# Four-layer graph network with hypergraph and attention layers, pipelined over graphs

A Trainium2 kernel in raw Bass, and a series of changes to it. Each change is traced through the code, then its result is given.

The kernel runs four layers on a stream of graphs: a projected aggregation, a hypergraph convolution, a second aggregation and an attention layer, each followed by a normalization. Every engine but SyncE runs the same software pipeline: eight unrolled steps, a loop of eight steps per trip, and drain steps, with each stage handling the graph that lies a lag, set through the `LAG_` constants, behind the step. SyncE loads and stores groups of four graphs; TensorE multiplies into eight named PSUM banks; ScalarE evacuates banks and evaluates exponentials; VectorE does residuals, scales and scores; GpSimd does reciprocal square roots and side sums. Pipeline buffers are rings of two graphs, two groups or eight slots. Counting semaphores, mostly one per product, order the engines: `made` waits until a graph's product exists, and `freed` waits until the ring slot's earlier graph has been consumed.

## The inputs

The reference program's inputs, by name, type and shape:

~~~text
x: float32 [64, 128, 256]
adj: float32 [64, 128, 128]
L0_gnn_W: float32 [256, 512]
L1_gnn_W1: float32 [512, 256]
L1_gnn_b1: float32 [512]
L1_gnn_gamma: float32 [512]
L1_gnn_beta: float32 [512]
L1_gnn_W2: float32 [256, 512]
L1_gnn_b2: float32 [256]
L2_gnn_W: float32 [256, 256]
L2_gnn_b: float32 [256]
L3_gnn_W: float32 [256, 256]
L3_gnn_a: float32 [512, 1]
~~~

## The kernel

This version passes the check below.

~~~python
from contextlib import ExitStack
import concourse.bass as bass
from concourse import mybir
ALU = mybir.AluOpType
ACT = mybir.ActivationFunctionType
AX = mybir.AxisListType
F32 = mybir.dt.float32
F32R = mybir.dt.float32r
EPS_DEG = 1e-6
EPS_LN = 1e-5
ALPHA = 0.2
NEG_INF = -9000000000000000.0
TINY = 1.1754944e-38
LOWEST = -3.0e38
GROUP = 4
UNROLL = 8
LAG_PREP = 0
LAG_ADJ = 2
LAG_L0 = 4
LAG_L1A = 4
LAG_L1B = 5
LAG_L2 = 6
LAG_L3 = 7
def build(nc, x, x_t, adj, adj_t, edge_w, ident, w0_t, w1_t, b1, gamma, beta, w2_t, b2, w_l2, b_l2,
          w_l3, w_l3_t, attn, out):
    G, P, _, F = x.shape
    GRAPHS = G * GROUP
    KT = F // P
    H = w1_t.shape[2]
    HT = H // P
    DRAIN = LAG_L3
    with ExitStack() as ctx:
        def sb(name, shape, dt=F32):
            return ctx.enter_context(nc.sbuf_tensor(name, shape, dt))
        def bank(name):
            return ctx.enter_context(nc.psum_tensor(name, [P, 512], F32))
        def sem(name):
            return ctx.enter_context(nc.semaphore(name))
        identity = sb("identity", [P, P])
        w0_raw = sb("w0_raw", [P, KT, 2 * F])
        w0_hi = sb("w0_hi", [P, KT, 2 * F], F32R)
        w0_lo = sb("w0_lo", [P, KT, 2 * F], F32R)
        w1_raw = sb("w1_raw", [P, KT, H])
        w1_hi = sb("w1_hi", [P, KT, H], F32R)
        w1_lo = sb("w1_lo", [P, KT, H], F32R)
        w2_raw = sb("w2_raw", [P, HT, F])
        w2_gamma = sb("w2_gamma", [P, HT, F])
        wl2 = sb("wl2", [P, KT, F])
        wl3 = sb("wl3", [P, KT, F])
        wl3_t = sb("wl3_t", [P, KT, F])
        b1_row = sb("b1_row", [P, H])
        b2_row = sb("b2_row", [P, F])
        bl2_row = sb("bl2_row", [P, F])
        gamma_col = sb("gamma_col", [P, HT])
        beta_col = sb("beta_col", [P, HT])
        attn_col = sb("attn_col", [P, 2 * KT])
        w2_beta_row = sb("w2_beta_row", [P, F])
        wa_row = sb("wa_row", [P, 2, F])
        eps_col = sb("eps_col", [P, 1])
        minus_half = sb("minus_half", [P, 1])
        edge_w_sb = sb("edge_w_sb", [P, GRAPHS])
        x_in = sb("x_in", [P, 2, GROUP, F])
        xt_in = sb("xt_in", [P, 2, GROUP, KT, P])
        a_in = sb("a_in", [P, 2, GROUP, P])
        at_in = sb("at_in", [P, 2, GROUP, P])
        out_st = sb("out_st", [P, 2, GROUP, F])
        deg = sb("deg", [P, 2, GROUP])
        deg_max = sb("deg_max", [P, 2, GROUP])
        deg_inv = sb("deg_inv", [P, 2, GROUP])
        deg_raw_inv = sb("deg_raw_inv", [P, 2, GROUP])
        deg_ratio = sb("deg_ratio", [P, 2, GROUP])
        a_norm = sb("a_norm", [P, 2, GROUP, P])
        h_t = sb("h_t", [P, 2, GROUP, P])
        edge_n = sb("edge_n", [P, 2, GROUP])
        edge_n1 = sb("edge_n1", [P, 2, GROUP])
        edge_inv = sb("edge_inv", [P, 2, GROUP])
        s_rhs = sb("s_rhs", [P, 2, GROUP, P + 2])
        mask = sb("mask", [P, 2, GROUP, P])
        penalty = sb("penalty", [P, 2, GROUP, P])
        adj_sb = sb("adj_sb", [P, 8, 2 * P + 2])
        dn_max = sb("dn_max", [P, 8])
        dn_rec = sb("dn_rec", [P, 8])
        dn = sb("dn", [P, 8])
        dn_rowsum = sb("dn_rowsum", [P, 8])
        xt_hi = sb("xt_hi", [P, 2, KT, P], F32R)
        xt_lo = sb("xt_lo", [P, 2, KT, P], F32R)
        pb_sb = sb("pb_sb", [P, 2, F])
        y0 = sb("y0", [P, 2, F])
        x1 = sb("x1", [P, 2, F])
        z_hi = sb("z_hi", [P, 2, KT * P], F32R)
        z_lo = sb("z_lo", [P, 2, KT * P], F32R)
        u = sb("u", [P, 2, H])
        h = sb("h", [P, 2, H])
        hn = sb("hn", [P, 2, H])
        sh_t = sb("sh_t", [P, 2, HT * P])
        base_a = sb("base_a", [P, 2, F])
        base_b = sb("base_b", [P, 2, F])
        base_c = sb("base_c", [P, 2, F])
        base = sb("base", [P, 2, F])
        y1 = sb("y1", [P, 2, F])
        x2 = sb("x2", [P, 2, F])
        x2_b = sb("x2_b", [P, 2, F])
        ax_t = sb("ax_t", [P, 2, KT * P])
        y2 = sb("y2", [P, 2, F])
        x3 = sb("x3", [P, 2, F])
        x3_m1 = sb("x3_m1", [P, 2, F])
        junk = sb("junk", [P, 2, 2, F])
        wh = sb("wh", [P, 2, 2])
        z_att = sb("z_att", [P, 2, P])
        e_att = sb("e_att", [P, 2, P])
        em_att = sb("em_att", [P, 2, P])
        m_att = sb("m_att", [P, 2])
        nm_att = sb("nm_att", [P, 2])
        p_att = sb("p_att", [P, 2, P])
        sum_att = sb("sum_att", [P, 2])
        inv_att = sb("inv_att", [P, 2])
        att_t = sb("att_t", [P, 2, P])
        ax3_t = sb("ax3_t", [P, 2, KT * P])
        exp_h = sb("exp_h", [P, 2, F])
        elu_x = sb("elu_x", [P, 2, F])
        y3 = sb("y3", [P, 2, F])
        NORMS = ("l0", "l1a", "l1b", "l2", "l3")
        stats = {n: sb(f"stats_{n}", [P, 2, 6]) for n in NORMS}
        mean_var = {n: sb(f"mean_var_{n}", [P, 2, 2]) for n in NORMS}
        var_eps = {n: sb(f"var_eps_{n}", [P, 2]) for n in NORMS}
        rstd = {n: sb(f"rstd_{n}", [P, 2]) for n in NORMS}
        bank_l0 = bank("bank_l0")
        bank_conv1 = bank("bank_conv1")
        bank_sh = bank("bank_sh")
        bank_conv2 = bank("bank_conv2")
        bank_agg = bank("bank_agg")
        bank_l2 = bank("bank_l2")
        bank_l3 = bank("bank_l3")
        bank_adj = bank("bank_adj")
        first_loads = sem("first_loads")
        late_loads = sem("late_loads")
        consts_set = sem("consts_set")
        w_rounded = sem("w_rounded")
        w_split = sem("w_split")
        w2_scaled = sem("w2_scaled")
        rows_made = sem("rows_made")
        rows_kept = sem("rows_kept")
        x_loaded = [sem(f"x_loaded{i}") for i in range(2)]
        xt_loaded = [sem(f"xt_loaded{i}") for i in range(2)]
        a_loaded = [sem(f"a_loaded{i}") for i in range(2)]
        at_loaded = [sem(f"at_loaded{i}") for i in range(2)]
        stored = [sem(f"stored{i}") for i in range(2)]
        deg_sum = sem("deg_sum")
        deg_clamped = sem("deg_clamped")
        deg_inverted = sem("deg_inverted")
        deg_raw_inverted = sem("deg_raw_inverted")
        ratio_ready = sem("ratio_ready")
        a_normed = sem("a_normed")
        h_ready = sem("h_ready")
        edges_counted = sem("edges_counted")
        edges_clamped = sem("edges_clamped")
        edges_inverted = sem("edges_inverted")
        s_rhs_ready = sem("s_rhs_ready")
        w_col_ready = sem("w_col_ready")
        mask_ready = sem("mask_ready")
        penalty_ready = sem("penalty_ready")
        dn_clamped = sem("dn_clamped")
        dn_inverted = sem("dn_inverted")
        dn_ready = sem("dn_ready")
        dn_rowsum_ready = sem("dn_rowsum_ready")
        adj_done = sem("adj_done")
        adj_kept = sem("adj_kept")
        xt_rounded = sem("xt_rounded")
        xt_split = sem("xt_split")
        l0_projected = sem("l0_projected")
        pb_kept = sem("pb_kept")
        l0_done = sem("l0_done")
        sx_done = sem("sx_done")
        z_rounded = sem("z_rounded")
        z_split = sem("z_split")
        conv1_done = sem("conv1_done")
        u_ready = sem("u_ready")
        h_relu = sem("h_relu")
        sh_done = sem("sh_done")
        sh_kept = sem("sh_kept")
        conv2_done = sem("conv2_done")
        base_a_ready = sem("base_a_ready")
        base_b_ready = sem("base_b_ready")
        base_c_ready = sem("base_c_ready")
        base_ready = sem("base_ready")
        x2_b_ready = sem("x2_b_ready")
        ax_done = sem("ax_done")
        ax_kept = sem("ax_kept")
        l2_done = sem("l2_done")
        wh1_ready = sem("wh1_ready")
        wh2_ready = sem("wh2_ready")
        src_done = sem("src_done")
        z_att_ready = sem("z_att_ready")
        e_att_ready = sem("e_att_ready")
        em_att_ready = sem("em_att_ready")
        nm_att_ready = sem("nm_att_ready")
        p_att_ready = sem("p_att_ready")
        inv_att_ready = sem("inv_att_ready")
        att_ready = sem("att_ready")
        ax3_done = sem("ax3_done")
        ax3_kept = sem("ax3_kept")
        l3_done = sem("l3_done")
        exp_ready = sem("exp_ready")
        x3_m1_ready = sem("x3_m1_ready")
        elu_x_ready = sem("elu_x_ready")
        y_ready = {n: sem(f"y_{n}_ready") for n in NORMS if n != "l1a"}
        stats_ready = {n: sem(f"stats_{n}_ready") for n in NORMS}
        moments_ready = {n: sem(f"moments_{n}_ready") for n in NORMS}
        var_eps_ready = {n: sem(f"var_eps_{n}_ready") for n in NORMS}
        rstd_ready = {n: sem(f"rstd_{n}_ready") for n in NORMS}
        normed = {n: sem(f"normed_{n}") for n in NORMS}
        y_ready["l1a"] = h_relu
        FIRST, LATE = 3, 11
        def exists(b, k):
            return not isinstance(b, int) or 0 <= b + k < GRAPHS
        def made(eng, s, b, k):
            eng.wait_ge(s, b + (k + 1))
        def freed(eng, s, b, k, ring=2):
            if isinstance(b, int) and b + k - ring < 0:
                return
            eng.wait_ge(s, b + (k - ring + 1))
        def plain(eng):
            eng.wait_ge(consts_set, 3)
        def group_made(eng, s, b, k):
            eng.wait_ge(s, b + (k - k % GROUP + GROUP))
        def pair_made(eng, s, b, k):
            eng.wait_ge(s, b + (k - k % 2 + 2))
        def loaded(eng, sems, b, k):
            eng.wait_ge(sems[k // GROUP % 2], b * 2 + (k // UNROLL * 16 + 16))
        def run(eng, step):
            for k in range(UNROLL):
                step(0, k)
            with eng.Fori(UNROLL, GRAPHS, UNROLL) as b:
                for k in range(UNROLL):
                    step(b, k)
            for k in range(DRAIN):
                step(GRAPHS, k)
        def stage(f, b, k, lag):
            if exists(b, k - lag):
                f(b, k - lag)
        block = ctx.enter_context(nc.Block())
        @block.sync
        def _(sp):
            def load_adj(q, i):
                if not isinstance(q, int):
                    sp.wait_ge(a_normed, q * UNROLL + (i * GROUP - GROUP))
                    sp.wait_ge(w_col_ready, q * UNROLL + (i * GROUP - GROUP))
                    sp.wait_ge(penalty_ready, q * UNROLL + (i * GROUP - GROUP))
                sp.dma_start(at_in[:, i], adj_t[q * 2 + i]).then_inc(at_loaded[i], 16)
                sp.dma_start(a_in[:, i], adj[q * 2 + i]).then_inc(a_loaded[i], 16)
            def load_x(q, i):
                if not isinstance(q, int):
                    sp.wait_ge(xt_split, q * UNROLL + (i * GROUP - GROUP))
                    sp.wait_ge(y_ready["l0"], q * UNROLL + (i * GROUP - GROUP))
                sp.dma_start(xt_in[:, i], x_t[q * 2 + i]).then_inc(xt_loaded[i], 16)
                sp.dma_start(x_in[:, i], x[q * 2 + i]).then_inc(x_loaded[i], 16)
            def store(q, i):
                sp.wait_ge(normed["l3"], q * UNROLL + (i * GROUP + GROUP))
                sp.dma_start(out[q * 2 + i], out_st[:, i]).then_inc(stored[i], 16)
            load_adj(0, 0)
            sp.dma_start(identity[:], ident).then_inc(first_loads, 16)
            sp.dma_start(edge_w_sb[:], edge_w).then_inc(first_loads, 16)
            sp.dma_start(w0_raw[:], w0_t).then_inc(first_loads, 16)
            load_x(0, 0)
            late = ((w1_raw[:], w1_t), (b1_row[:], b1.partition_broadcast(P)),
                    (gamma_col[:], gamma), (beta_col[:], beta), (attn_col[:], attn),
                    (w2_raw[:], w2_t), (wl3_t[:], w_l3_t),
                    (b2_row[:], b2.partition_broadcast(P)), (wl2[:], w_l2),
                    (bl2_row[:], b_l2.partition_broadcast(P)), (wl3[:], w_l3))
            assert len(late) == LATE
            for dst, src in late:
                sp.dma_start(dst, src).then_inc(late_loads, 16)
            load_adj(0, 1)
            load_x(0, 1)
            with sp.Fori(1, GRAPHS // UNROLL) as q:
                for i in range(2):
                    load_adj(q, i)
                    load_x(q, i)
                    store(q - 1, i)
            for i in range(2):
                store(GRAPHS // UNROLL - 1, i)
            for i in range(2):
                sp.wait_ge(stored[i], 16 * (G // 2))
        @block.tensor
        def _(pe):
            def chunk(t, c):
                return t[:, c * P:(c + 1) * P]
            pe.wait_ge(late_loads, 16 * LATE)
            for c in range(HT):
                mm = pe.matmul(bank_conv2[:, 0:F], beta_col[:, c:c + 1].to_broadcast([P, P]),
                               w2_raw[:, c], start=(c == 0), stop=(c == HT - 1))
            for a in range(2):
                for c in range(KT):
                    col = attn_col[:, a * KT + c:a * KT + c + 1]
                    mm = pe.matmul((bank_l2, bank_l3)[a][:, 0:F], col.to_broadcast([P, P]),
                                   wl3_t[:, c], start=(c == 0), stop=(c == KT - 1))
            mm.then_inc(rows_made, 1)
            def adjacency(b, k):
                s, i, j = k % 8, k // GROUP % 2, k % GROUP
                group_made(pe, a_normed, b, k)
                group_made(pe, s_rhs_ready, b, k)
                group_made(pe, w_col_ready, b, k)
                freed(pe, adj_kept, b, k, 1)
                j_lag = LAG_L3 - LAG_ADJ
                if not isinstance(b, int) or b + k - j_lag >= 0:
                    pe.wait_ge(z_att_ready, b + (k - j_lag + 1))
                pe.transpose(bank_adj[:, 0:P], a_norm[:, i, j], identity[:])
                pe.matmul(bank_adj[:, P:2 * P + 2], h_t[:, i, j], s_rhs[:, i, j],
                          start=True, stop=True).then_inc(adj_done, 1)
            def split_product(psum, hi, lo, w_hi, w_lo, ready):
                for c in range(KT):
                    pe.matmul(psum[:], hi[c], w_hi[:, c], start=(c == 0), stop=False)
                    pe.matmul(psum[:], hi[c], w_lo[:, c], start=False, stop=False)
                    mm = pe.matmul(psum[:], lo[c], w_hi[:, c], start=False, stop=(c == KT - 1))
                mm.then_inc(ready, 1)
            def l0_project(b, k):
                r = k % 2
                made(pe, xt_rounded, b, k)
                made(pe, xt_split, b, k)
                freed(pe, y_ready["l0"], b, k, 1)
                split_product(bank_l0, [xt_hi[:, r, c] for c in range(KT)],
                              [xt_lo[:, r, c] for c in range(KT)], w0_hi, w0_lo, l0_projected)
            def l0_aggregate(b, k):
                made(pe, pb_kept, b, k)
                made(pe, adj_kept, b, k)
                pe.matmul(bank_l0[:, 0:F], adj_sb[:, k % 8, 0:P], pb_sb[:, k % 2],
                          start=False, stop=True, skip_group_check=True).then_inc(l0_done, 1)
            def aggregate(psum, stationary, moving, n, ready):
                for c in range(n):
                    mm = pe.matmul(chunk(psum, c), chunk(stationary, c), moving,
                                   start=True, stop=True)
                mm.then_inc(ready, 1)
            def product(psum, stationary, w, n, ready):
                for c in range(n):
                    mm = pe.matmul(psum[:, 0:F], chunk(stationary, c), w[:, c],
                                   start=(c == 0), stop=(c == n - 1))
                mm.then_inc(ready, 1)
            def conv1_aggregate(b, k):
                made(pe, normed["l0"], b, k)
                freed(pe, z_split, b, k, 1)
                freed(pe, ax_kept, b, k, LAG_L2 - LAG_L1A)
                aggregate(bank_agg, x1[:, k % 2], adj_sb[:, k % 8, P:2 * P], KT, sx_done)
            def conv1_product(b, k):
                r = k % 2
                made(pe, z_split, b, k)
                freed(pe, u_ready, b, k, 1)
                split_product(bank_conv1, [chunk(z_hi[:, r], c) for c in range(KT)],
                              [chunk(z_lo[:, r], c) for c in range(KT)], w1_hi, w1_lo, conv1_done)
            def conv2_aggregate(b, k):
                made(pe, normed["l1a"], b, k)
                freed(pe, sh_kept, b, k, 1)
                aggregate(bank_sh, hn[:, k % 2], adj_sb[:, k % 8, P:2 * P], HT, sh_done)
            def conv2_product(b, k):
                made(pe, sh_kept, b, k)
                freed(pe, y_ready["l1b"], b, k, 1)
                product(bank_conv2, sh_t[:, k % 2], w2_gamma, HT, conv2_done)
            def l2_aggregate(b, k):
                made(pe, normed["l1b"], b, k)
                agg_lag = LAG_L2 - LAG_L1A - 1
                if not isinstance(b, int) or b + k + agg_lag < GRAPHS:
                    made(pe, z_split, b, k + agg_lag)
                aggregate(bank_agg, x2[:, k % 2], adj_sb[:, k % 8, 0:P], KT, ax_done)
            def l2_product(b, k):
                made(pe, ax_kept, b, k)
                freed(pe, ax3_kept, b, k, 2)
                freed(pe, y_ready["l2"], b, k, 1)
                product(bank_l2, ax_t[:, k % 2], wl2, KT, l2_done)
            def l3_sources(b, k):
                made(pe, wh1_ready, b, k)
                adj_ahead = min(LAG_L3 - LAG_ADJ - 1, GRAPHS - 1 - (b + k) if isinstance(b, int) else 8)
                made(pe, adj_kept, b, k + adj_ahead)
                pe.transpose(bank_adj[:, 0:P], wh[:, k % 2, 0:1].to_broadcast([P, P]),
                             identity[:]).then_inc(src_done, 1)
            def l3_aggregate(b, k):
                made(pe, att_ready, b, k)
                younger = min(1, GRAPHS - 1 - (b + k) if isinstance(b, int) else 1)
                made(pe, y_ready["l2"], b, k + younger)
                aggregate(bank_l2, x3[:, k % 2], att_t[:, k % 2], KT, ax3_done)
            def l3_product(b, k):
                made(pe, ax3_kept, b, k)
                freed(pe, elu_ready, b, k, 1)
                product(bank_l3, ax3_t[:, k % 2], wl3, KT, l3_done)
            elu_ready = y_ready["l3"]
            def step(b, k):
                if isinstance(b, int) and b == 0 and k == LAG_L0:
                    pe.wait_ge(w_split, 2)
                    pe.wait_ge(w2_scaled, 1)
                    pe.wait_ge(rows_kept, 1)
                stage(l0_project, b, k, LAG_L0)
                stage(l3_sources, b, k, LAG_L3)
                stage(adjacency, b, k, LAG_ADJ)
                stage(l0_aggregate, b, k, LAG_L0)
                stage(l2_aggregate, b, k, LAG_L2)
                stage(conv2_aggregate, b, k, LAG_L1B)
                stage(l2_product, b, k, LAG_L2)
                stage(conv2_product, b, k, LAG_L1B)
                stage(l3_aggregate, b, k, LAG_L3)
                stage(conv1_aggregate, b, k, LAG_L1A)
                stage(l3_product, b, k, LAG_L3)
                stage(conv1_product, b, k, LAG_L1A)
            run(pe, step)
        @block.scalar
        def _(act):
            act.wait_ge(first_loads, 16 * FIRST)
            act.activation(w0_hi[:], w0_raw[:], ACT.Copy).then_inc(w_rounded, 1)
            act.wait_ge(late_loads, 16 * LATE)
            act.activation(w1_hi[:], w1_raw[:], ACT.Copy).then_inc(w_rounded, 1)
            def edge_weights(b, k):
                i = k // GROUP % 2
                if not isinstance(b, int) or b + k >= 2 * GROUP:
                    act.wait_ge(adj_done, b + (k - GROUP))
                else:
                    act.wait_ge(consts_set, 3)
                loaded(act, at_loaded, b, k)
                act.activation(s_rhs[:, i, :, P:P + 1], at_in[:, i, :, 0:1],
                               ACT.Copy).then_inc(w_col_ready, GROUP)
            def keep_adj(b, k):
                made(act, adj_done, b, k)
                act.activation(adj_sb[:, k % 8], bank_adj[:, 0:2 * P + 2],
                               ACT.Copy).then_inc(adj_kept, 1)
            def round_xt(b, k):
                loaded(act, xt_loaded, b, k)
                freed(act, l0_projected, b, k)
                act.activation(xt_hi[:, k % 2], xt_in[:, k // GROUP % 2, k % GROUP],
                               ACT.Copy).then_inc(xt_rounded, 1)
            def keep_pb(b, k):
                made(act, l0_projected, b, k)
                freed(act, l0_done, b, k)
                act.activation(pb_sb[:, k % 2], bank_l0[:, F:2 * F], ACT.Copy).then_inc(pb_kept, 1)
            def round_z(b, k):
                made(act, sx_done, b, k)
                freed(act, conv1_done, b, k)
                act.activation(z_hi[:, k % 2], bank_agg[:, 0:KT * P], ACT.Copy).then_inc(z_rounded, 1)
            def relu_u(b, k):
                made(act, u_ready, b, k)
                freed(act, normed["l1a"], b, k)
                act.activation(h[:, k % 2], u[:, k % 2], ACT.Relu).then_inc(h_relu, 1)
            def keep_sh(b, k):
                made(act, sh_done, b, k)
                freed(act, conv2_done, b, k)
                act.activation(sh_t[:, k % 2], bank_sh[:], ACT.Copy).then_inc(sh_kept, 1)
            def base_beta(b, k):
                pair_made(act, dn_rowsum_ready, b, k)
                freed(act, base_b_ready, b, k)
                act.activation(base_a[:, k % 2], w2_beta_row[:], ACT.Copy,
                               scale=dn_rowsum[:, k % 8:k % 8 + 1]).then_inc(base_a_ready, 1)
            def keep_ax(b, k):
                made(act, ax_done, b, k)
                freed(act, l2_done, b, k)
                act.activation(ax_t[:, k % 2], bank_agg[:, 0:KT * P], ACT.Copy).then_inc(ax_kept, 1)
            def exp_att(b, k):
                r = k % 2
                made(act, nm_att_ready, b, k)
                freed(act, att_ready, b, k)
                act.activation(p_att[:, r], em_att[:, r], ACT.Exp, bias=nm_att[:, r:r + 1],
                               accum_out=sum_att[:, r:r + 1]).then_inc(p_att_ready, 1)
            def keep_ax3(b, k):
                made(act, ax3_done, b, k)
                freed(act, l3_done, b, k)
                act.activation(ax3_t[:, k % 2], bank_l2[:, 0:KT * P], ACT.Copy).then_inc(ax3_kept, 1)
            def minus_one(b, k):
                made(act, normed["l2"], b, k)
                freed(act, elu_x_ready, b, k)
                act.activation(x3_m1[:, k % 2], x3[:, k % 2], ACT.Copy, bias=-1.0)\
                    .then_inc(x3_m1_ready, 1)
            def exp_elu(b, k):
                made(act, l3_done, b, k)
                freed(act, elu_x_ready, b, k)
                act.activation(exp_h[:, k % 2], bank_l3[:, 0:F], ACT.Exp).then_inc(exp_ready, 1)
            def step(b, k):
                if isinstance(b, int) and b == 0 and k == LAG_L0:
                    act.wait_ge(rows_kept, 1)
                if k % GROUP == 0:
                    stage(edge_weights, b, k, LAG_PREP)
                stage(round_xt, b, k, LAG_L0 - 1)
                stage(keep_pb, b, k, LAG_L0)
                stage(keep_adj, b, k, LAG_ADJ)
                stage(base_beta, b, k, LAG_L1A)
                stage(keep_ax, b, k, LAG_L2)
                stage(keep_sh, b, k, LAG_L1B)
                stage(exp_att, b, k, LAG_L3)
                stage(minus_one, b, k, LAG_L3)
                stage(keep_ax3, b, k, LAG_L3)
                stage(round_z, b, k, LAG_L1A)
                stage(exp_elu, b, k, LAG_L3)
                stage(relu_u, b, k, LAG_L1A)
            run(act, step)
        @block.vector
        def _(dve):
            def norm_moments(n, y, b, k):
                r = k % 2
                freed(dve, moments_ready[n], b, k)
                made(dve, y_ready[n], b, k)
                dve.bn_stats(stats[n][:, r], y[:, r]).then_inc(stats_ready[n], 1)
                plain(dve)
                made(dve, stats_ready[n], b, k)
                freed(dve, normed[n], b, k)
                dve.bn_aggr(mean_var[n][:, r], stats[n][:, r]).then_inc(moments_ready[n], 1)
            def norm_apply(n, y, dst, b, k):
                r = k % 2
                made(dve, rstd_ready[n], b, k)
                dve.tensor_scalar(dst, y[:, r], mean_var[n][:, r, 0:1], rstd[n][:, r:r + 1],
                                  ALU.subtract, ALU.mult).then_inc(normed[n], 1)
            dve.memset(minus_half[:], -0.5).then_inc(consts_set, 1)
            dve.memset(eps_col[:], EPS_LN).then_inc(consts_set, 1)
            dve.memset(s_rhs[:, :, :, P + 1:P + 2], 1.0).then_inc(consts_set, 1)
            def split_w0():
                dve.wait_ge(w_rounded, 1)
                dve.tensor_tensor(w0_lo[:], w0_raw[:], w0_hi[:].bitcast(F32), ALU.subtract)\
                    .then_inc(w_split, 1)
            def late_weights():
                dve.wait_ge(w_rounded, 2)
                dve.tensor_tensor(w1_lo[:], w1_raw[:], w1_hi[:].bitcast(F32), ALU.subtract)\
                    .then_inc(w_split, 1)
                for c in range(HT):
                    ins = dve.tensor_scalar(w2_gamma[:, c], w2_raw[:, c], gamma_col[:, c:c + 1], None,
                                            ALU.mult)
                ins.then_inc(w2_scaled, 1)
                dve.wait_ge(rows_made, 1)
                dve.tensor_copy(w2_beta_row[:], bank_conv2[:, 0:F])
                dve.tensor_copy(wa_row[:, 0], bank_l2[:, 0:F])
                dve.tensor_copy(wa_row[:, 1], bank_l3[:, 0:F]).then_inc(rows_kept, 1)
            def degrees(b, k):
                i = k // GROUP % 2
                loaded(dve, a_loaded, b, k)
                dve.tensor_reduce(deg[:, i], a_in[:, i], AX.X, ALU.add).then_inc(deg_sum, GROUP)
                group_made(dve, deg_sum, b, k)
                dve.tensor_scalar(deg_max[:, i], deg[:, i], EPS_DEG, None, ALU.max)\
                    .then_inc(deg_clamped, GROUP)
                dve.reciprocal(deg_raw_inv[:, i], deg[:, i]).then_inc(deg_raw_inverted, GROUP)
                group_made(dve, deg_clamped, b, k)
                dve.reciprocal(deg_inv[:, i], deg_max[:, i]).then_inc(deg_inverted, GROUP)
                group_made(dve, deg_raw_inverted, b, k)
                dve.tensor_tensor(deg_ratio[:, i], deg_max[:, i], deg_raw_inv[:, i], ALU.mult)\
                    .then_inc(ratio_ready, GROUP)
            def incidence(b, k):
                i = k // GROUP % 2
                loaded(dve, at_loaded, b, k)
                if not isinstance(b, int) or b + k >= 2 * GROUP:
                    dve.wait_ge(adj_done, b + (k - GROUP))
                dve.tensor_scalar(h_t[:, i], at_in[:, i], 0.0, None, ALU.not_equal)\
                    .then_inc(h_ready, GROUP)
                group_made(dve, h_ready, b, k)
                dve.tensor_reduce(edge_n[:, i], h_t[:, i], AX.X, ALU.add)\
                    .then_inc(edges_counted, GROUP)
            def edge_scale(b, k):
                i = k // GROUP % 2
                group_made(dve, edges_counted, b, k)
                dve.tensor_scalar(edge_n1[:, i], edge_n[:, i], 1.0, None, ALU.max)\
                    .then_inc(edges_clamped, GROUP)
                group_made(dve, edges_clamped, b, k)
                dve.reciprocal(edge_inv[:, i], edge_n1[:, i]).then_inc(edges_inverted, GROUP)
            def masks(b, k):
                i = k // GROUP % 2
                dve.tensor_scalar(mask[:, i], at_in[:, i], 0.5, None, ALU.is_gt)\
                    .then_inc(mask_ready, GROUP)
                dve.tensor_scalar(penalty[:, i], at_in[:, i], 0.5, NEG_INF, ALU.is_le, ALU.mult)\
                    .then_inc(penalty_ready, GROUP)
            def node_scale(b, k):
                s = k % 8 - 1
                raw = adj_sb[:, s:s + 2, 2 * P]
                made(dve, adj_kept, b, k)
                dve.tensor_scalar(dn_max[:, s:s + 2], raw, TINY, None, ALU.max).then_inc(dn_clamped, 2)
                pair_made(dve, dn_clamped, b, k)
                dve.reciprocal(dn_rec[:, s:s + 2], dn_max[:, s:s + 2]).then_inc(dn_inverted, 2)
                pair_made(dve, dn_inverted, b, k)
                dve.scalar_tensor_tensor(out=dn[:, s:s + 2], in0=raw, scalar=0.0, in1=dn_rec[:, s:s + 2],
                                         op0=ALU.is_gt, op1=ALU.mult).then_inc(dn_ready, 2)
                pair_made(dve, dn_ready, b, k)
                dve.tensor_tensor(dn_rowsum[:, s:s + 2], dn[:, s:s + 2], adj_sb[:, s:s + 2, 2 * P + 1],
                                  ALU.mult).then_inc(dn_rowsum_ready, 2)
            def l0_residual(b, k):
                r = k % 2
                made(dve, l0_done, b, k)
                loaded(dve, x_loaded, b, k)
                freed(dve, normed["l0"], b, k)
                dve.scalar_tensor_tensor(out=y0[:, r], in0=bank_l0[:, 0:F], scalar=0.0,
                                         in1=x_in[:, k // GROUP % 2, k % GROUP],
                                         op0=ALU.max, op1=ALU.add).then_inc(y_ready["l0"], 1)
                norm_moments("l0", y0, b, k)
            def l0_norm(b, k):
                freed(dve, sx_done, b, k)
                freed(dve, base_c_ready, b, k)
                norm_apply("l0", y0, x1[:, k % 2], b, k)
            def split_z(b, k):
                r = k % 2
                made(dve, z_rounded, b, k)
                freed(dve, conv1_done, b, k)
                dve.tensor_tensor(z_lo[:, r], bank_agg[:, 0:KT * P], z_hi[:, r].bitcast(F32),
                                  ALU.subtract).then_inc(z_split, 1)
            def conv1_bias(b, k):
                r, s = k % 2, k % 8
                made(dve, conv1_done, b, k)
                pair_made(dve, dn_ready, b, k)
                freed(dve, h_relu, b, k)
                dve.scalar_tensor_tensor(out=u[:, r], in0=bank_conv1[:], scalar=dn[:, s:s + 1],
                                         in1=b1_row[:], op0=ALU.mult, op1=ALU.add)\
                    .then_inc(u_ready, 1)
            def hidden_moments(b, k):
                norm_moments("l1a", h, b, k)
            def hidden_norm(b, k):
                freed(dve, sh_done, b, k)
                norm_apply("l1a", h, hn[:, k % 2], b, k)
            def l1_residual(b, k):
                r, s = k % 2, k % 8
                made(dve, conv2_done, b, k)
                made(dve, base_ready, b, k)
                freed(dve, normed["l1b"], b, k)
                dve.scalar_tensor_tensor(out=y1[:, r], in0=bank_conv2[:, 0:F], scalar=dn[:, s:s + 1],
                                         in1=base[:, r], op0=ALU.mult, op1=ALU.add)\
                    .then_inc(y_ready["l1b"], 1)
                norm_moments("l1b", y1, b, k)
            def l1_norm(b, k):
                freed(dve, ax_done, b, k)
                freed(dve, x2_b_ready, b, k)
                norm_apply("l1b", y1, x2[:, k % 2], b, k)
            def l2_residual(b, k):
                r = k % 2
                made(dve, l2_done, b, k)
                made(dve, x2_b_ready, b, k)
                freed(dve, normed["l2"], b, k)
                dve.scalar_tensor_tensor(out=y2[:, r], in0=bank_l2[:, 0:F],
                                         scalar=deg_ratio_ring[:, k % 8:k % 8 + 1],
                                         in1=x2_b[:, r], op0=ALU.mult, op1=ALU.add)\
                    .then_inc(y_ready["l2"], 1)
                norm_moments("l2", y2, b, k)
            deg_ratio_ring = deg_ratio[:].rearrange("p i j -> p (i j)")
            def l2_norm(b, k):
                r = k % 2
                freed(dve, ax3_done, b, k)
                freed(dve, x3_m1_ready, b, k)
                norm_apply("l2", y2, x3[:, r], b, k)
                made(dve, normed["l2"], b, k)
                freed(dve, src_done, b, k)
                dve.tensor_tensor_reduce(junk[:, r, 0], x3[:, r], wa_row[:, 0], 1.0, 0.0,
                                         ALU.mult, ALU.add, wh[:, r, 0:1]).then_inc(wh1_ready, 1)
                dve.tensor_tensor_reduce(junk[:, r, 1], x3[:, r], wa_row[:, 1], 1.0, 0.0,
                                         ALU.mult, ALU.add, wh[:, r, 1:2]).then_inc(wh2_ready, 1)
            def scores(b, k):
                r, i, j = k % 2, k // GROUP % 2, k % GROUP
                made(dve, src_done, b, k)
                made(dve, wh2_ready, b, k)
                group_made(dve, mask_ready, b, k)
                freed(dve, p_att_ready, b, k)
                dve.scalar_tensor_tensor(out=z_att[:, r], in0=bank_adj[:, 0:P], scalar=wh[:, r, 1:2],
                                         in1=mask[:, i, j], op0=ALU.add, op1=ALU.mult)\
                    .then_inc(z_att_ready, 1)
                made(dve, z_att_ready, b, k)
                dve.scalar_tensor_tensor(out=e_att[:, r], in0=z_att[:, r], scalar=ALPHA,
                                         in1=z_att[:, r], op0=ALU.mult, op1=ALU.max)\
                    .then_inc(e_att_ready, 1)
                plain(dve)
                made(dve, e_att_ready, b, k)
                dve.tensor_tensor_reduce(em_att[:, r], e_att[:, r], penalty[:, i, j], 1.0, LOWEST,
                                         ALU.add, ALU.max, m_att[:, r:r + 1]).then_inc(em_att_ready, 1)
                made(dve, em_att_ready, b, k)
                dve.tensor_scalar(nm_att[:, r:r + 1], m_att[:, r:r + 1], -1.0, None, ALU.mult)\
                    .then_inc(nm_att_ready, 1)
            def attention(b, k):
                r = k % 2
                made(dve, p_att_ready, b, k)
                dve.reciprocal(inv_att[:, r:r + 1], sum_att[:, r:r + 1]).then_inc(inv_att_ready, 1)
                made(dve, inv_att_ready, b, k)
                freed(dve, ax3_done, b, k)
                dve.tensor_scalar(att_t[:, r], p_att[:, r], inv_att[:, r:r + 1], None, ALU.mult)\
                    .then_inc(att_ready, 1)
            def elu_residual(b, k):
                r = k % 2
                made(dve, exp_ready, b, k)
                made(dve, x3_m1_ready, b, k)
                dve.scalar_tensor_tensor(out=elu_x[:, r], in0=exp_h[:, r], scalar=1.0,
                                         in1=x3_m1[:, r], op0=ALU.min, op1=ALU.add)\
                    .then_inc(elu_x_ready, 1)
                made(dve, elu_x_ready, b, k)
                freed(dve, normed["l3"], b, k)
                dve.scalar_tensor_tensor(out=y3[:, r], in0=bank_l3[:, 0:F], scalar=0.0,
                                         in1=elu_x[:, r], op0=ALU.max, op1=ALU.add)\
                    .then_inc(y_ready["l3"], 1)
                norm_moments("l3", y3, b, k)
            def l3_norm(b, k):
                i, j = k // GROUP % 2, k % GROUP
                if j == 0 and (not isinstance(b, int) or b + k >= 2 * GROUP):
                    dve.wait_ge(stored[i], b * 2 + (k // UNROLL * 16))
                norm_apply("l3", y3, out_st[:, i, j], b, k)
            def step(b, k):
                if isinstance(b, int) and b == 0 and k == 1:
                    split_w0()
                if isinstance(b, int) and b == 0 and k == 2:
                    late_weights()
                stage(scores, b, k, LAG_L3)
                stage(l1_norm, b, k, LAG_L2)
                if k % GROUP == 0:
                    stage(degrees, b, k, LAG_PREP)
                    stage(incidence, b, k, LAG_PREP)
                    stage(edge_scale, b, k, LAG_PREP)
                if k % GROUP == 3:
                    stage(masks, b, k - 3, LAG_PREP)
                if k % 2 == 1:
                    stage(node_scale, b, k, LAG_ADJ)
                stage(hidden_norm, b, k, LAG_L1B)
                stage(attention, b, k, LAG_L3)
                stage(l0_residual, b, k, LAG_L0)
                stage(l2_residual, b, k, LAG_L2)
                stage(l0_norm, b, k, LAG_L0)
                stage(l1_residual, b, k, LAG_L1B)
                stage(l2_norm, b, k, LAG_L2)
                stage(split_z, b, k, LAG_L1A)
                stage(elu_residual, b, k, LAG_L3)
                stage(conv1_bias, b, k, LAG_L1A)
                stage(hidden_moments, b, k, LAG_L1A)
                stage(l3_norm, b, k, LAG_L3)
            run(dve, step)
        @block.gpsimd
        def _(pool):
            def rsqrt(n, b, k):
                r = k % 2
                made(pool, moments_ready[n], b, k)
                freed(pool, normed[n], b, k)
                pool.tensor_tensor(var_eps[n][:, r:r + 1], mean_var[n][:, r, 1:2], eps_col[:],
                                   ALU.add).then_inc(var_eps_ready[n], 1)
                made(pool, var_eps_ready[n], b, k)
                pool.tensor_tensor(rstd[n][:, r:r + 1], var_eps[n][:, r:r + 1], minus_half[:],
                                   ALU.pow).then_inc(rstd_ready[n], 1)
            def scale_group(b, k):
                i = k // GROUP % 2
                group_made(pool, deg_inverted, b, k)
                if not isinstance(b, int) or b + k >= 2 * GROUP:
                    pool.wait_ge(adj_done, b + (k - GROUP))
                pool.tensor_tensor(a_norm[:, i], a_in[:, i],
                                   deg_inv[:, i].unsqueeze(2).to_broadcast([P, GROUP, P]),
                                   ALU.mult).then_inc(a_normed, GROUP)
            def scale_edges(b, k):
                i = k // GROUP % 2
                group_made(pool, edges_inverted, b, k)
                pool.tensor_tensor(s_rhs[:, i, :, 0:P], h_t[:, i],
                                   edge_inv[:, i].unsqueeze(2).to_broadcast([P, GROUP, P]),
                                   ALU.mult).then_inc(s_rhs_ready, GROUP)
            def split_xt(b, k):
                r = k % 2
                made(pool, xt_rounded, b, k)
                freed(pool, l0_projected, b, k)
                pool.tensor_tensor(xt_lo[:, r], xt_in[:, k // GROUP % 2, k % GROUP],
                                   xt_hi[:, r].bitcast(F32), ALU.subtract).then_inc(xt_split, 1)
            def base_sum(b, k):
                r = k % 2
                made(pool, base_a_ready, b, k)
                made(pool, normed["l0"], b, k)
                freed(pool, base_ready, b, k)
                pool.tensor_tensor(base_b[:, r], base_a[:, r], b2_row[:], ALU.add)\
                    .then_inc(base_b_ready, 1)
                pool.tensor_scalar(base_c[:, r], x1[:, r], 2.0, 0.0, ALU.mult, ALU.add)\
                    .then_inc(base_c_ready, 1)
                made(pool, base_b_ready, b, k)
                made(pool, base_c_ready, b, k)
                freed(pool, y_ready["l1b"], b, k)
                pool.tensor_tensor(base[:, r], base_b[:, r], base_c[:, r], ALU.add)\
                    .then_inc(base_ready, 1)
            def l2_bias(b, k):
                made(pool, normed["l1b"], b, k)
                freed(pool, y_ready["l2"], b, k)
                pool.tensor_tensor(x2_b[:, k % 2], x2[:, k % 2], bl2_row[:], ALU.add)\
                    .then_inc(x2_b_ready, 1)
            def step(b, k):
                if isinstance(b, int) and b == 0 and k == 0:
                    pool.wait_ge(consts_set, 3)
                if isinstance(b, int) and b == 0 and k == LAG_L0:
                    pool.wait_ge(late_loads, 16 * LATE)
                if k % GROUP == 0:
                    stage(scale_group, b, k, LAG_PREP)
                if k % GROUP == 1:
                    stage(scale_edges, b, k - 1, LAG_PREP)
                stage(split_xt, b, k, LAG_L0 - 1)
                stage(l2_bias, b, k, LAG_L2)
                for n, lag in (("l0", LAG_L0),):
                    stage(lambda b, k: rsqrt(n, b, k), b, k, lag)
                stage(lambda b, k: rsqrt("l2", b, k), b, k, LAG_L2)
                stage(base_sum, b, k, LAG_L1A)
                stage(lambda b, k: rsqrt("l1b", b, k), b, k, LAG_L1B)
                stage(lambda b, k: rsqrt("l3", b, k), b, k, LAG_L3)
                stage(lambda b, k: rsqrt("l1a", b, k), b, k, LAG_L1A)
            run(pool, step)
def kernel(x, adj, L0_gnn_W, L1_gnn_W1, L1_gnn_b1, L1_gnn_gamma, L1_gnn_beta, L1_gnn_W2, L1_gnn_b2,
           L2_gnn_W, L2_gnn_b, L3_gnn_W, L3_gnn_a):
    import numpy as np
    import concourse.bacc as bacc
    from concourse.bass_utils import run_bass_kernel_spmd
    x, adj = np.asarray(x), np.asarray(adj)
    n, p, f = x.shape
    groups, kt = n // GROUP, f // p
    def rows(w):
        w = np.asarray(w)
        return w.reshape(w.shape[0] // p, p, w.shape[1]).transpose(1, 0, 2)
    def cols(v):
        return np.asarray(v).reshape(-1, p).T
    w0, w3 = np.asarray(L0_gnn_W), np.asarray(L3_gnn_W)
    arrays = {
        "x_nodes": x.reshape(groups, GROUP, p, f).transpose(0, 2, 1, 3),
        "x_feats": x.reshape(groups, GROUP, p, kt, p).transpose(0, 4, 1, 3, 2),
        "adj_rows": adj.reshape(groups, GROUP, p, p).transpose(0, 2, 1, 3),
        "adj_cols": adj.reshape(groups, GROUP, p, p).transpose(0, 3, 1, 2),
        "edge_w": adj[:, 0, :].T,
        "ident": np.eye(p, dtype=x.dtype),
        "w0_t": rows(np.concatenate([w0[:, :f].T, w0[:, f:].T], axis=1)),
        "w1_t": rows(np.asarray(L1_gnn_W1).T),
        "b1": np.asarray(L1_gnn_b1),
        "gamma": cols(L1_gnn_gamma),
        "beta": cols(L1_gnn_beta),
        "w2_t": rows(np.asarray(L1_gnn_W2).T),
        "b2": np.asarray(L1_gnn_b2),
        "w_l2": rows(L2_gnn_W),
        "b_l2": np.asarray(L2_gnn_b),
        "w_l3": rows(w3),
        "w_l3_t": rows(w3.T),
        "attn": cols(L3_gnn_a),
    }
    nc = bacc.Bacc("TRN2", target_bir_lowering=False, num_devices=1)
    ins, args = {}, []
    for name, a in arrays.items():
        a = np.ascontiguousarray(a)
        ins[f"in_{name}"] = a
        args.append(nc.dram_tensor(f"in_{name}", a.shape, mybir.dt.from_np(a.dtype),
                                   kind="ExternalInput").ap())
    out = nc.dram_tensor("out_x", (groups, p, GROUP, f), F32, kind="ExternalOutput").ap()
    build(nc, *args, out)
    r = run_bass_kernel_spmd(nc, [ins], core_ids=[0])
    got = r.results[0]["out_x"]
    return np.ascontiguousarray(got.transpose(0, 2, 1, 3)).reshape(n, p, f)
~~~

## The check

Each version is built for the chip and then run in the instruction-level simulator with its race detector on. The run must end, and the outputs must be finite and agree with the reference within bounds. A version can fail by a data race (a PSUM bank conflict among them), a semaphore race, a deadlock, NaN or inf, wrong values, a read of memory that it has not written, or a refusal by the build. The simulator fills memory that was never written with NaN and refuses most reads of bytes that still belong to an earlier tile.

## Change 1, to the kernel above

~~~diff
--- before.py
+++ after.py
@@ -746,10 +746,11 @@
                 made(pool, base_a_ready, b, k)
                 made(pool, normed["l0"], b, k)
                 freed(pool, base_ready, b, k)
+                plain(pool)
+                pool.tensor_scalar(base_c[:, r], x1[:, r], 2.0, 0.0, ALU.mult, ALU.add)\
+                    .then_inc(base_c_ready, 1)
                 pool.tensor_tensor(base_b[:, r], base_a[:, r], b2_row[:], ALU.add)\
                     .then_inc(base_b_ready, 1)
-                pool.tensor_scalar(base_c[:, r], x1[:, r], 2.0, 0.0, ALU.mult, ALU.add)\
-                    .then_inc(base_c_ready, 1)
                 made(pool, base_b_ready, b, k)
                 made(pool, base_c_ready, b, k)
                 freed(pool, y_ready["l1b"], b, k)
@@ -760,9 +761,15 @@
                 freed(pool, y_ready["l2"], b, k)
                 pool.tensor_tensor(x2_b[:, k % 2], x2[:, k % 2], bl2_row[:], ALU.add)\
                     .then_inc(x2_b_ready, 1)
+            def minus_one(b, k):
+                made(pool, normed["l2"], b, k)
+                freed(pool, elu_x_ready, b, k)
+                plain(pool)
+                pool.tensor_scalar(x3_m1[:, k % 2], x3[:, k % 2], -1.0, None, ALU.add)\
+                    .then_inc(x3_m1_ready, 1)
             def step(b, k):
                 if isinstance(b, int) and b == 0 and k == 0:
-                    pool.wait_ge(consts_set, 3)
+                    pool.wait_ge(consts_set, 1)
                 if isinstance(b, int) and b == 0 and k == LAG_L0:
                     pool.wait_ge(late_loads, 16 * LATE)
                 if k % GROUP == 0:
@@ -776,6 +783,7 @@
                 stage(lambda b, k: rsqrt("l2", b, k), b, k, LAG_L2)
                 stage(base_sum, b, k, LAG_L1A)
                 stage(lambda b, k: rsqrt("l1b", b, k), b, k, LAG_L1B)
+                stage(minus_one, b, k, LAG_L2)
                 stage(lambda b, k: rsqrt("l3", b, k), b, k, LAG_L3)
                 stage(lambda b, k: rsqrt("l1a", b, k), b, k, LAG_L1A)
             run(pool, step)
~~~

The change issues `base_c` ahead of `base_b` on GpSimd, adds a GpSimd `minus_one` beside the ScalarE one, and lowers GpSimd's opening `consts_set` wait to 1. Two things are to be checked: whether each graph's `x3_m1` write and `x3_m1_ready` increment come from one engine only, and whether `eps_col` is written before the first `rsqrt` reads it.

ScalarE's `stage(minus_one, b, k, LAG_L3)` remains, so both engines write x3 - 1 into `x3_m1` slot g % 2, and `x3_m1_ready` rises twice per graph. GpSimd writes graph g in step g+6, ahead of `rsqrt("l3", b, k)` for g-1 and `rsqrt("l1a", b, k)` for g+2. By the Trainium skill's GPSIMD Engine Reference each core finishes one instruction's share before the next, so either `rstd_ready` covers that write. `l3_norm` takes the first in step g+6, before `scores` feeds ScalarE's `exp_att` and then `minus_one`; for graph 0, `keep_sh` of graph 2 depends on the second.

`elu_residual` also waits `exp_ready`, raised behind ScalarE's `minus_one` in a strict FIFO queue (the Trainium skill, PSUM — Partial Sum Buffer). It therefore follows both writes and precedes `l2_norm` of g+2; both writers of g+2 wait for `elu_x_ready` >= g+1.

The first `rsqrt` waits `moments_ready`. Its `bn_aggr` follows `plain(dve)`, which needs `consts_set` at 3, and `eps_col`'s memset is one of those three. So the two writers are ordered, and `eps_col` is written in time.

Verdict: it passes the check.

Result: the version passed the check.

## Change 2, to the kernel above

~~~diff
--- before.py
+++ after.py
@@ -301,7 +301,7 @@
                 group_made(pe, s_rhs_ready, b, k)
                 group_made(pe, w_col_ready, b, k)
                 freed(pe, adj_kept, b, k, 1)
-                j_lag = LAG_L3 - LAG_ADJ
+                j_lag = LAG_L3 - LAG_ADJ + 1
                 if not isinstance(b, int) or b + k - j_lag >= 0:
                     pe.wait_ge(z_att_ready, b + (k - j_lag + 1))
                 pe.transpose(bank_adj[:, 0:P], a_norm[:, i, j], identity[:])
~~~

The change raises `j_lag` in `adjacency` by one, so its wait on `z_att_ready` names a graph one earlier than before. Two things are to be checked: whether `scores` has read the row that `l3_sources` put in `bank_adj` before the transpose in `adjacency` overwrites it, and whether the `b + k - j_lag >= 0` guard skips the wait only where `bank_adj` holds no unread row.

In step t TensorE runs `l3_sources` for graph t-7 and then `adjacency` for graph t-2. Step 7 therefore puts the row of graph 0 in `bank_adj[:, 0:P]` and goes on to `adjacency` for graph 5. With `j_lag` at 6, `adjacency` for a waits for `z_att_ready` >= a-5, the scores of graph a-6, while the row just placed belongs to a-5.

At graph 5 the guard evaluates 0 + 5 - 6 = -1, so even that wait is skipped while row 0 is unread. The other waits of `adjacency` are three group counts of 8, produced in steps 4 and 5, and `adj_kept` >= 5, which `l3_sources` has already awaited.

VectorE's `scores` for graph 0 may read `bank_adj[:, 0:P]` once `src_done` is 1 and its other inputs are there. By that moment TensorE may also run the transpose into the same columns and the matmul into `bank_adj[:, P:2 * P + 2]`. The Trainium skill's PSUM — Partial Sum Buffer states that two engines on one bank and quadrant collide even at disjoint columns. The read and these writes are unordered.

Verdict: it fails with a data race.

Result: the version failed with a data race.

~~~text
PsumBankConflict: PSUM bank conflict (core 0): DVE READ(bank_adj) and the earlier PE WRITE(bank_adj) both use PSUM bank 7, partitions 0-31, and nothing orders them: the earlier instruction is PE instruction #92 and engine DVE is only synchronized with PE instructions through #90. Two engines may not access one 2048-byte PSUM bank within the same 32-partition quadrant at the same time, reads included and whether or not their bytes overlap (here partitions 0-127 on PE and 0-127 on DVE): the bank is one single-ported RAM per partition and the hardware does not arbitrate. On trn2 the NEFF runs to completion and NRT reports TRAINIUM_NC_ERROR_TYPE_PSUM_COLLISION (NRT_EXEC_COMPLETED_WITH_ERR, code 1004), a colliding read can return corrupted data and a colliding Activation or DVE write is mostly dropped; measured for every pairing of a PE write, an Activation read or write and a DVE read or write in one block, clean across quadrants and across banks. Order the two with a semaphore wait, or put them on different banks. (neuron-cc's scheduler fences such pairs, in a pass concourse does not run; Tile serializes the accesses to each PSUM bank.)
[cut]
~~~

## Change 3, to the kernel above

~~~diff
--- before.py
+++ after.py
@@ -15,12 +15,12 @@
 GROUP = 4
 UNROLL = 8
 LAG_PREP = 0
-LAG_ADJ = 2
-LAG_L0 = 4
-LAG_L1A = 4
-LAG_L1B = 5
-LAG_L2 = 6
-LAG_L3 = 7
+LAG_ADJ = 1
+LAG_L0 = 3
+LAG_L1A = 3
+LAG_L1B = 4
+LAG_L2 = 5
+LAG_L3 = 6
 def build(nc, x, x_t, adj, adj_t, edge_w, ident, w0_t, w1_t, b1, gamma, beta, w2_t, b2, w_l2, b_l2,
           w_l3, w_l3_t, attn, out):
     G, P, _, F = x.shape
@@ -695,7 +695,7 @@
                     stage(edge_scale, b, k, LAG_PREP)
                 if k % GROUP == 3:
                     stage(masks, b, k - 3, LAG_PREP)
-                if k % 2 == 1:
+                if (k - LAG_ADJ) % 2 == 1:
                     stage(node_scale, b, k, LAG_ADJ)
                 stage(hidden_norm, b, k, LAG_L1B)
                 stage(attention, b, k, LAG_L3)
~~~

The change lowers every lag except `LAG_PREP` by one and ties the step of `node_scale` to `LAG_ADJ`. Two things are to be checked: whether `node_scale` still takes complete even-odd pairs of `adj_sb` slots before `base_beta` and `conv1_bias` need them, and whether `a_norm`, `s_rhs`, `mask` and `penalty` are produced in time for the earlier consumers without a circular wait.

With `LAG_ADJ` at 1, `(k - LAG_ADJ) % 2 == 1` selects even steps t, so `node_scale` receives the odd graph g = t-1. Then `s = k % 8 - 1` is 0, 2, 4 or 6, the slots of g-1 and g, and `made(dve, adj_kept, b, k)` waits for count g+1, so both are filled. Graphs 0 and 1 are scaled in step 2. `base_beta` and `conv1_bias` take graph 0 in step 3 and wait for pair count 2. Every pair is complete one step before its even graph needs it.

Group m is prepared from step 4m: GpSimd writes `a_norm` there, and `s_rhs` as its first work in step 4m+1. `adjacency` for graph 4m runs in TensorE's step 4m+1 and waits for 4m+4. GpSimd's step 4m handles older graphs otherwise, and its `adj_done` count of 4m-4 comes from TensorE's step 4m-4, so no circle forms.

`mask` and `penalty` are written in step 4m+3. Their old slots are last read by `scores` of graph 4m-5 in step 4m+1, and the new values are first read in step 4m+6.

Verdict: it passes the check.

Result: the version passed the check.

## Change 4, to the kernel above

~~~diff
--- before.py
+++ after.py
@@ -367,7 +367,7 @@
                 product(bank_l2, ax_t[:, k % 2], wl2, KT, l2_done)
             def l3_sources(b, k):
                 made(pe, wh1_ready, b, k)
-                adj_ahead = min(LAG_L3 - LAG_ADJ - 1, GRAPHS - 1 - (b + k) if isinstance(b, int) else 8)
+                adj_ahead = min(LAG_L3 - LAG_ADJ, GRAPHS - 1 - (b + k) if isinstance(b, int) else 8)
                 made(pe, adj_kept, b, k + adj_ahead)
                 pe.transpose(bank_adj[:, 0:P], wh[:, k % 2, 0:1].to_broadcast([P, P]),
                              identity[:]).then_inc(src_done, 1)
~~~

The change raises `adj_ahead` in `l3_sources` by one, so its wait on `adj_kept` names a graph one later. Two things are to be checked: whether the `adj_kept` count awaited in `l3_sources` can be reached from `adjacency` calls that precede it in TensorE's program order, and whether the `min` keeps that count within `GRAPHS` in the drain steps.

TensorE's step t calls `l3_sources` for graph t-7 before `adjacency` for graph t-2. Steps 2 to 6 issue `adjacency` for graphs 0 to 4, so `adj_done` and then `adj_kept` can reach 5. In step 7, `l3_sources` for graph 0 computes `adj_ahead` as `LAG_L3 - LAG_ADJ` = 5 and waits for `adj_kept` >= 0 + 5 + 1 = 6.

The sixth increment is `keep_adj` for graph 5 on ScalarE, which first waits for `adj_done` >= 6. That count is raised by the matmul of `adjacency` for graph 5, the stage that stands directly after `l3_sources` in the same TensorE step. TensorE waits for ScalarE with `adj_kept` at 5, and ScalarE waits for TensorE with `adj_done` at 5. VectorE joins them: `scores` for graph 0 needs `src_done` at 1, which the blocked transpose would raise.

In the drain the second operand of `min` keeps the awaited index at or below GRAPHS-1, so the count never exceeds `GRAPHS`. That bound holds, but the circle closes in step 7, before the drain.

Verdict: it deadlocks.

Result: the version deadlocked.

~~~text
DeadlockException: Deadlock detected!
simulate(): machine quiescent with 9 timeline(s) still parked — deadlock:
  Core 0: PE waits for ACT, ACT waits for PE.
  The program has branches, so an instruction said to be still to come may never run.
  Core 0: PE is stuck at I-306 (Matmult, kernel.py:372): adj_kept (Sem137) is 5 and must be >= 6. ACT I-1282 (Activation, kernel.py:419) would add 1, but ACT is stuck at it; 10 more instructions would add to it.
  Core 0: ACT is stuck at I-1282 (Activation, kernel.py:419): adj_done (Sem136) is 5 and must be >= 6. PE I-313 (Matmult, kernel.py:308) would add 1, but comes 4 instructions after I-306, where PE is stuck; 10 more instructions would add to it.
[cut]
~~~

## Change 5, to the kernel above

~~~diff
--- before.py
+++ after.py
@@ -580,7 +580,7 @@
                 norm_moments("l0", y0, b, k)
             def l0_norm(b, k):
                 freed(dve, sx_done, b, k)
-                freed(dve, base_c_ready, b, k)
+                freed(dve, base_b_ready, b, k)
                 norm_apply("l0", y0, x1[:, k % 2], b, k)
             def split_z(b, k):
                 r = k % 2
@@ -641,7 +641,6 @@
                 made(dve, src_done, b, k)
                 made(dve, wh2_ready, b, k)
                 group_made(dve, mask_ready, b, k)
-                freed(dve, p_att_ready, b, k)
                 dve.scalar_tensor_tensor(out=z_att[:, r], in0=bank_adj[:, 0:P], scalar=wh[:, r, 1:2],
                                          in1=mask[:, i, j], op0=ALU.add, op1=ALU.mult)\
                     .then_inc(z_att_ready, 1)
~~~

The change makes `l0_norm` wait on `base_b_ready` instead of `base_c_ready` and removes the `p_att_ready` wait from `scores`. Two things are to be checked: whether GpSimd's read of `x1` for `base_c` is complete before `l0_norm` rewrites that slot, and whether `exp_att` has finished with `em_att` and `nm_att` before `scores` rewrites their slots.

`base_sum` on GpSimd issues `base_b` before `base_c`, so `base_b_ready` >= g-1 does not by itself cover the read of `x1` for graph g-2. The same `base_sum` then executes `made(pool, base_c_ready, b, k)`, count g-1, before adding `base`, all in GpSimd's step g+2. `rsqrt("l0", b, k)` for graph g comes later, in GpSimd's step g+4. `norm_apply`, called by `l0_norm` for g, waits for `rstd_ready[n]` >= g+1 from that `rsqrt` before it writes `x1[:, k % 2]`. The read of the old slot is complete by then.

`exp_att` for g-2 reads `em_att` and `nm_att` in slot g % 2 and raises `p_att_ready` to g-1 on completion. VectorE's `attention` for g-2 runs in step g+5 and opens with `made(dve, p_att_ready, b, k)`, the same count of g-1. `scores` for g runs in VectorE's step g+7, two steps further along the same program. So that wait has been passed before `scores` rewrites `em_att`, `m_att` or `nm_att`, and each slot is free.

Verdict: it passes the check.

Result: the version passed the check.

## Change 6, on top of change 5

~~~diff
--- before.py
+++ after.py
@@ -502,7 +502,6 @@
                 dve.tensor_scalar(dst, y[:, r], mean_var[n][:, r, 0:1], rstd[n][:, r:r + 1],
                                   ALU.subtract, ALU.mult).then_inc(normed[n], 1)
             dve.memset(minus_half[:], -0.5).then_inc(consts_set, 1)
-            dve.memset(eps_col[:], EPS_LN).then_inc(consts_set, 1)
             dve.memset(s_rhs[:, :, :, P + 1:P + 2], 1.0).then_inc(consts_set, 1)
             def split_w0():
                 dve.wait_ge(w_rounded, 1)
@@ -641,6 +640,7 @@
                 made(dve, src_done, b, k)
                 made(dve, wh2_ready, b, k)
                 group_made(dve, mask_ready, b, k)
+                freed(dve, p_att_ready, b, k)
                 dve.scalar_tensor_tensor(out=z_att[:, r], in0=bank_adj[:, 0:P], scalar=wh[:, r, 1:2],
                                          in1=mask[:, i, j], op0=ALU.add, op1=ALU.mult)\
                     .then_inc(z_att_ready, 1)
~~~

The change removes the memset of `eps_col` with its `consts_set` increment and restores the `p_att_ready` wait at the head of `scores`. Two things are to be checked: whether `consts_set` reaches the count that `plain`, `edge_weights` and GpSimd's first step wait for, and whether the `eps_col` that `rsqrt` reads has been written.

VectorE's opening now holds two memsets that carry `.then_inc(consts_set, 1)`: `minus_half` and column `P + 1` of `s_rhs`. They bring `consts_set` to 2. `plain` asks for 3, the first `edge_weights` takes `act.wait_ge(consts_set, 3)`, and GpSimd's step 0 opens with `pool.wait_ge(consts_set, 3)`. GpSimd halts ahead of `scale_group`, and ScalarE halts ahead of its write to `s_rhs`.

With `scale_group` blocked, `a_normed` stays 0. TensorE stops in `adjacency` for graph 0, which needs 4, and SyncE stops in `load_adj` at q = 1, i = 0, which needs 8 + 0 - 4 = 4. ScalarE cannot reach `keep_adj`, so `adj_kept` stays 0 and VectorE stops in `node_scale` for graph 1, which needs 2. Both memsets lie behind VectorE, so the count rests at 2 and all five programs are parked.

The removed line was also the write of `eps_col`, which `rsqrt` still reads. That second fault lies in GpSimd's step 4, where the first `rsqrt` stands; the stop in step 0 is met first.

Verdict: it deadlocks.

Result: the version deadlocked.

~~~text
DeadlockException: Deadlock detected!
simulate(): machine quiescent with 5 timeline(s) still parked — deadlock:
  The program has branches, so an instruction said to be still to come may never run.
  Core 0: PL is stuck at I-3532 (EventSemaphore, just before kernel.py:728): consts_set (Sem102) is 2 and must be >= 3. Everything found on this core that adds to it has run; DVE I-1809 (Memset, kernel.py:505) is the last in program order.
  Core 0: ACT is stuck at I-1213 (EventSemaphore, just before kernel.py:415): consts_set (Sem102) is 2 and must be >= 3. Everything found on this core that adds to it has run; DVE I-1809 (Memset, kernel.py:505) is the last in program order.
[cut]
~~~
